# A change to a kernel

A Trainium2 kernel in raw Bass. Each change is traced through the code before it is run; then its result is given, and at the end why.

## The inputs

From the reference program:

~~~python
kernel_name = 'mk_adaln_d2_jaxref_r4_621a87'
~~~

The reference program's inputs, by name, type and shape:

~~~text
L0_attn_x: float32 [4, 1024, 256]
L0_attn_W_in: float32 [256, 1024]
L0_attn_conv_w: float32 [512, 4]
L0_attn_conv_b: float32 [512]
L0_attn_W_x: float32 [512, 33]
L0_attn_dt_w: float32 [512]
L0_attn_dt_b: float32 [512]
L0_attn_A_log: float32 [512, 16]
L0_attn_D: float32 [512]
L0_attn_W_out: float32 [512, 256]
L0_ffn_Wr: float32 [256, 8]
L0_ffn_W1: float32 [8, 256, 384]
L0_ffn_W2: float32 [8, 384, 256]
L0_ffn_W3: float32 [8, 256, 384]
L0_c: float32 [4, 256]
L0_wmod: float32 [256, 1536]
L1_attn_Wqkv: float32 [3072, 256]
L1_attn_Wo: float32 [256, 1024]
L1_ffn_gate_w: float32 [16, 256]
L1_ffn_w1: float32 [16, 256, 512]
L1_ffn_w2: float32 [16, 512, 256]
L1_c: float32 [4, 256]
L1_wmod: float32 [256, 1536]
~~~

## The kernel

This version passes the check below. Parts that the changes do not touch are left out, as marked.

~~~python
from contextlib import ExitStack
import numpy as np
import concourse.bass as bass
from concourse import mybir
ALU = mybir.AluOpType
ACT = mybir.ActivationFunctionType
F32 = mybir.dt.float32
U32, I32 = mybir.dt.uint32, mybir.dt.int32
AX_X = mybir.AxisListType.X
P = 128
B, T, E = 4, 1024, 256
TILES = B * T // P
TPB = T // P
KE = E // P
EPS_LN = 1e-5
DI, NS, DC = 512, 16, 4
MD = DI // P
CH = 512
CPB = T // CH
CT = CH // P
# ... lines 21 to 23 left out
RING_B = 2
# ... lines 25 to 27 left out
TILES0 = SLOTS0 // P
HEADS, DH = 8, 128
EXPERTS1, F1 = 16, 512
# ... lines 31 to 36 stand in the diff
class Shared:
    pass
class Semaphores:
    def __init__(self, nc, prefix):
        self.nc, self.prefix, self.taken = nc, prefix, []
    def __enter__(self):
        return self
    def __call__(self, name):
        self.taken.append(self.nc.alloc_semaphore(self.prefix + name))
        return self.taken[-1]
    def __exit__(self, *failure):
        if not any(failure):
            self.nc.clear_and_free_semaphores(self.taken)
            self.nc.all_engine_barrier()
# ... lines 51 to 57 left out
def phase_prepare(nc, d, sh):
    with ExitStack() as ctx:
        sb = lambda name, shape: ctx.enter_context(nc.sbuf_tensor(name, shape, F32))
        sem = ctx.enter_context(Semaphores(nc, "prep_"))
# ... lines 62 to 64 left out
        rows = sb("rows", [P, 2, 6, E])
# ... lines 66 to 68 left out
        c_in, wmod_in, a_in, x_in = sem("c_in"), [sem("wmod0_in"), sem("wmod1_in")], sem("a_in"), [sem(f"x{b}_in") for b in range(B)]
        small_in, c_ready, mod_done, a_exp = sem("small_in"), sem("c_ready"), sem("mod_done"), sem("a_exp")
        rows_ready, rows_out, chain = sem("rows_ready"), sem("rows_out"), sem("chain")
        ident_set, wx_set = sem("ident_set"), sem("wx_set")
        block = ctx.enter_context(nc.Block())
        @block.sync
        def _(sp):
# ... lines 76 to 95 left out
        def _(pool):
            nc.gpsimd.memset(sh.zeros[:], 0.0)
            nc.gpsimd.memset(sh.ident[:], 0.0).then_inc(ident_set, 1)
            pool.wait_ge(ident_set, 1)
            nc.gpsimd.affine_select(out=sh.ident[:], in_=sh.ident[:], compare_op=ALU.not_equal, fill=1.0, base=0,
                                    pattern=[[-1, P]], channel_multiplier=1).then_inc(ident_set, 1)
        @block.scalar
        def _(act):
            act.wait_ge(c_in, 16)
            nc.scalar.activation(c_act[:], c_t[:], ACT.Silu).then_inc(c_ready, 1)
            act.wait_ge(a_in, 16)
            nc.scalar.activation(a_log[:], a_log[:], ACT.Exp).then_inc(a_exp, 1)
        @block.tensor
        def _(pe):
            pe.wait_ge(c_ready, 1)
            for l in range(2):
                pe.wait_ge(wmod_in[l], 16)
                for n in range(3):
                    for k in range(KE):
                        last = nc.tensor.matmul(mod_ps[0:B, l, n, :], c_act[:, l, k, :], wmod[:, l, k, n * 512:(n + 1) * 512],
                                                start=(k == 0), stop=(k == KE - 1))
                last.then_inc(mod_done, 1)
        @block.vector
        def _(dve):
# ... lines 120 to 122 left out
            for l in range(2):
                dve.wait_ge(mod_done, l + 1)
                for j in range(6):
                    src = mod_ps[0:B, l, j // 2, (j % 2) * E:(j % 2 + 1) * E]
                    dst = rows[0:B, l, j, :]
# ... lines 128 to 159 left out
def load_mods(sp, d, sh, layer, part, mods_in):
    sp.dma_start(sh.mods[:], d["mod_rows"][layer, 3 * part:3 * part + 3].partition_broadcast(P)).then_inc(mods_in, 16)
def norm_rows(nc, dve, sh, half, rows, half_ready, row_ready, rows_freed):
    ring = rows.shape[1]
# ... lines 164 to 180 left out
def phase_norm_turn(nc, d, sh):
    with ExitStack() as ctx:
        sb = lambda name, shape: ctx.enter_context(nc.sbuf_tensor(f"nt_{name}", shape, F32))
        sem = ctx.enter_context(Semaphores(nc, "nt_"))
# ... lines 185 to 188 left out
        mods_in, var_ready, std_ready, chain = sem("mods_in"), sem("var_ready"), sem("std_ready"), sem("chain")
        half_ready, row_ready, turn_done, turn_copied = sem("half_ready"), sem("row_ready"), sem("turn_done"), sem("turn_copied")
        stored = [sem(f"stored{i}") for i in range(CPB)]
        block = ctx.enter_context(nc.Block())
        @block.sync
        def _(sp):
            load_mods(sp, d, sh, 0, 0, mods_in)
            with sp.Fori(0, B) as b:
                for th in range(CPB):
                    sp.wait_ge(turn_copied, b * TPB + (th + 1) * CT + 4)
                    sp.dma_start(d["h_turned"][bass.ds(b * CPB + th, 1)].rearrange("o p k t -> (o p) k t"),
                                 h_chunk[:, th]).then_inc(stored[th], 16)
            for th in range(CPB):
                sp.wait_ge(stored[th], 16 * B + 1)
        @block.scalar
        def _(act):
            act.wait_ge(var_ready, 1)
            nc.scalar.activation(sh.var[:], sh.var[:], ACT.Sqrt).then_inc(std_ready, 1)
            with act.Fori(0, B) as b:
                for j in range(TPB):
                    if j % CT == 0:
                        act.wait_ge(stored[j // CT], b * 16 + 1)
                    act.wait_ge(turn_done, b * TPB + j + 5)
                    nc.scalar.copy(h_chunk[:, j // CT, :, (j % CT) * P:(j % CT + 1) * P], turned[j % 4][:]).then_inc(turn_copied, 1)
        @block.tensor
        def _(pe):
            pe.sem_inc(turn_done, 4)
            pe.sem_inc(turn_copied, 4)
            pe.sem_inc(row_ready, 4)
            for th in range(CPB):
                pe.sem_inc(stored[th], 1)
            with pe.Fori(0, B) as b:
                for j in range(TPB):
                    pe.wait_ge(row_ready, b * TPB + j + 5)
                    pe.wait_ge(turn_copied, b * TPB + j + 1)
                    for k in range(KE):
                        last = nc.tensor.transpose(turned[j % 4][:, k, :], h_row[:, j % 4, k * P:(k + 1) * P], sh.ident[:])
                    last.then_inc(turn_done, 1)
        @block.vector
        def _(dve):
            link = link_on(dve, chain)
            finish_stats(nc, dve, link, sh, var_ready, std_ready)
            dve.wait_ge(mods_in, 16)
            norm_rows(nc, dve, sh, half, h_row, half_ready, row_ready, lambda b, j: dve.wait_ge(turn_done, b * TPB + j + 1))
# ... lines 233 to 235 left out
def phase_mamba(nc, d, sh):
    with ExitStack() as ctx:
        sb = lambda name, shape: ctx.enter_context(nc.sbuf_tensor(name, shape, F32))
        ps = lambda name, shape: ctx.enter_context(nc.psum_tensor(name, shape, F32))
        sem = ctx.enter_context(Semaphores(nc, "ss_"))
        CHUNKS, HALVES, GH = B * CPB, MD // 2, NS // 2
        HS, GS = 2 * NS, 4
        GC = HALVES * GH
        OWN = (1, 5)
        PE_GROUPS = (0, 2, 3, 1, 4, 6, 5, 7)
        OTHER = tuple(g for g in range(GH) if g not in OWN)
        NO, NV = len(OWN), len(OTHER)
        RING_DA, RING_DBX, RING_H, RING_B, RING_C = 4, 3, 6, 2, 3
# ... lines 249 to 263 left out
        y_ps = [ps(f"y_ps{i}", [P, CH]) for i in range(2)]
# ... lines 265 to 274 left out
        S = {n: sem(n) for n in names}
# ... lines 276 to 278 left out
        block = ctx.enter_context(nc.Block())
# ... lines 280 to 287 left out
            return c * GC + hf * GH + g + 1
        def hc_at(c, s):
# ... lines 290 to 296 stand in the diff
                sp.wait_ge(S["bc_copied"], c + 1)
                sp.dma_start(d["bc_rows"][c], bc_sb[0:2 * NS, :]).then_inc(S["bc_stored"], 16)
            def load_b(c, hf, g):
# ... lines 300 to 304 left out
                sp.dma_start(b_all[:, at % RING_B], d["bc_rows"][c, 2 * g:2 * g + 2].partition_broadcast(P)).then_inc(b_loaded[at % RING_B], 16)
            def load_c(c, hf, g):
# ... lines 307 to 316 left out
                sp.dma_start(c_all[:, at % RING_C], d["bc_rows"][c, NS + 2 * g:NS + 2 * g + 2].partition_broadcast(P)).then_inc(c_loaded[at % RING_C], 16)
# ... lines 318 to 321 left out
                sp.dma_start(h_in[:, p], d["h_turned"][c]).then_inc(h_loaded[p], 16)
            def fill(c, g):
# ... lines 324 to 338 stand in the diff
                    hf, g = i // GH, i % GH
                    if i == GC - 2 and c + 1 < CHUNKS:
# ... lines 341 to 354 left out
        def _(pe):
# ... lines 356 to 455 left out
        def _(act):
# ... lines 457 to 524 left out
                nc.scalar.copy(sh.x[:, tile:tile + 2, :], proj_ps[pair][:].rearrange("p (i e) -> p i e", i=2)).then_inc(S["out_added"], 1)
# ... lines 526 to 701 left out
def phase_route(nc, d, sh):
    NE = EXPERTS0
    RT = 4
    with ExitStack() as ctx:
        sb = lambda name, shape, dt=F32: ctx.enter_context(nc.sbuf_tensor(f"rt_{name}", shape, dt))
        ps = lambda name, shape: ctx.enter_context(nc.psum_tensor(f"rt_{name}", shape, F32))
        sem = ctx.enter_context(Semaphores(nc, "rt_"))
# ... lines 709 to 715 left out
        cand = sb("cand", [P, TILES, NE])
        rank = sb("rank", [P, TILES, NE])
        mask = sb("mask", [P, 2, TILES, NE])
        both = sb("both", [P, TILES, NE])
        iota_e = sb("iota_e", [P, TILES, NE])
        top = sb("top", [P, 2, TILES])
        idx = sb("idx", [P, TILES])
# ... lines 723 to 726 left out
        before = sb("before", [P, NE, TILES])
# ... lines 728 to 731 left out
        offs = sb("offs", [P, NE])
        slot = sb("slot", [P, 2, TILES])
        wsum = sb("wsum", [P, TILES])
# ... lines 735 to 745 left out
        block = ctx.enter_context(nc.Block())
        @block.sync
        def _(sp):
            load_mods(sp, d, sh, 0, 1, mods_in)
            sp.dma_start(gate_w[:], d["L0_ffn_Wr"].rearrange("(k p) n -> p k n", p=P)).then_inc(gate_in, 16)
            with sp.Fori(0, B) as b:
                for th in range(CPB):
                    sp.wait_ge(row_ready, b * TPB + (th + 1) * CT + 4)
                    sp.dma_start(h_rows[:, bass.ds(b * TPB + th * CT, CT), :], row8[:, th * CT:(th + 1) * CT, :]).then_inc(rows_copied[th], 16)
            for e in range(EXPERTS0):
                for i, name in enumerate(("L0_ffn_W1", "L0_ffn_W3")):
                    sp.dma_start(sh.w13[:, e, i], d[name][e].rearrange("(k p) f -> p k f", p=P)).then_inc(sh.e0_w_in, 16)
                sp.dma_start(sh.w2_0[:, e], d["L0_ffn_W2"][e].rearrange("(m p) f -> p m f", p=P)).then_inc(sh.e0_w_in, 16)
# ... lines 759 to 781 left out
        def _(act):
            act.wait_ge(var_ready, 1)
            nc.scalar.activation(sh.var[:], sh.var[:], ACT.Sqrt).then_inc(std_ready, 1)
            with act.Fori(0, B) as b:
                for j in range(TPB):
                    act.wait_ge(row_turned, b * TPB + j + 1 + TPB)
                    act.wait_ge(logits_done, b * TPB + j + 1)
                    nc.scalar.copy(h_tr[:, j % RT], turned[j % RT][:]).then_inc(turn_copied, 1)
                act.wait_ge(logits_done, b * TPB + TPB + RT)
                nc.scalar.copy(logits[:, bass.ds(b * TPB, TPB), :], logit_ps[:]).then_inc(logits_copied, 1)
            act.wait_ge(logits_copied, B + 1)
            act.sem_inc(score_ready, 1)
            act.wait_ge(gap_ready, 1)
            nc.scalar.activation(sh.weight[:, 1], sh.weight[:, 1], ACT.Exp).then_inc(exp_ready, 1)
# ... lines 796 to 880 left out
def phase_experts0(nc, d, sh):
    U = 4
    with ExitStack() as ctx:
        sb = lambda name, shape: ctx.enter_context(nc.sbuf_tensor(f"e0_{name}", shape, F32))
        ps = lambda name, shape: ctx.enter_context(nc.psum_tensor(f"e0_{name}", shape, F32))
        sem = ctx.enter_context(Semaphores(nc, "e0_"))
        w13, w2 = sh.w13, sh.w2_0
        xs = sb("xs", [P, U, E])
# ... lines 889 to 892 left out
        ys = sb("ys", [P, U, E])
# ... lines 894 to 897 left out
        y_ps = ps("y_ps", [P, E])
        x_in, y_out = [sem(f"x_in{i}") for i in range(U)], [sem(f"y_out{i}") for i in range(U)]
        x_turned, x_copied, h_done, silu_done, prod_done, p_turned, p_copied, y_done, y_copied = (
            sem(n) for n in "x_turned x_copied h_done silu_done prod_done p_turned p_copied y_done y_copied".split())
        block = ctx.enter_context(nc.Block())
# ... lines 903 to 912 left out
        exists = lambda j: not isinstance(j, int) or 0 <= j < TILES0
        early = lambda j, n: isinstance(j, int) and j < n
        @block.sync
        def _(sp):
# ... lines 917 to 924 left out
            def body(j, r, q):
                if exists(j + 2):
                    load(j + 2, (r + 2) % U)
                if exists(j - 2):
                    store(j - 2, (r - 2) % U)
# ... lines 930 to 937 left out
        def _(pe):
# ... lines 939 to 970 left out
            def body(j, r, q):
                hidden(j, r)
                if exists(j - 1):
                    turn_p(j - 1, (r - 1) % U)
                if exists(j + 1):
                    turn_x(j + 1, (r + 1) % U, q + (r + 1) // U)
                if exists(j - 2):
                    output(j - 2, (r - 2) % U)
# ... lines 979 to 985 left out
        def _(act):
# ... lines 987 to 1001 left out
            def body(j, r, q):
                silu(j, r)
                if exists(j + 1):
                    copy_x(j + 1, (r + 1) % U)
                if exists(j - 2):
                    copy_y(j - 2, (r - 2) % U, q - (1 if r < 2 else 0))
# ... lines 1008 to 1014 left out
        def _(dve):
            def copy_p(j, r):
                dve.wait_ge(p_turned, j + 1)
                if not early(j, 2):
                    dve.wait_ge(y_done, j - 1)
                nc.vector.tensor_copy(pt[:, r % 2], p_ps[:]).then_inc(p_copied, 1)
            def multiply(j, r):
                dve.wait_ge(silu_done, j + 1)
                if not early(j, 2):
                    dve.wait_ge(p_turned, j - 1)
                nc.vector.tensor_tensor(prod[:, r % 2], act_h[:, r % 2], g_ps[r % 2][:], ALU.mult).then_inc(prod_done, 1)
            def body(j, r, q):
                if exists(j - 1):
                    copy_p(j - 1, (r - 1) % U)
                multiply(j, r)
            tiles(dve, body)
            copy_p(TILES0 - 1, U - 1)
def phase_experts1(nc, d, sh):
    S1 = CAP1 // P
    HALF = CAP1 // 2
    with ExitStack() as ctx:
        sb = lambda name, shape: ctx.enter_context(nc.sbuf_tensor(f"e1_{name}", shape, F32))
        ps = lambda name, shape: ctx.enter_context(nc.psum_tensor(f"e1_{name}", shape, F32))
# ... lines 1038 to 1052 stand in the diff
        def experts(eng, body):
            for r in range(2):
                body(r, r, 0)
            with eng.Fori(1, EXPERTS1 // 2 - 1) as q:
                for r in range(2):
                    body(q * 2 + r, r, q)
            for r in range(2):
                body(EXPERTS1 - 2 + r, r, EXPERTS1 // 2 - 1)
        exists = lambda e: not isinstance(e, int) or e < EXPERTS1
# ... lines 1062 to 1071 stand in the diff
                one = bass.ds(e, 1)
# ... lines 1073 to 1088 stand in the diff
                if t == 0:
                    pe.wait_ge(x_in[r], q * 16 + 16)
                if not early(e, 1) or t >= 2:
                    pe.wait_ge(x_copied, e * S1 + t - 1)
# ... lines 1093 to 1095 left out
            def hidden(e, r, q):
                pe.wait_ge(x_copied, (e + 1) * S1)
                pe.wait_ge(w1_in[r], q * 16 + 16)
                for n in range(NH):
                    m, part = n // 2, n % 2
# ... lines 1101 to 1116 left out
            def body(e, r, q):
                hidden(e, r, q)
                for t in range(S1):
                    if exists(e + 1):
                        turn_x(e + 1, 1 - r, q + r, t)
                    output(e, r, q, t)
# ... lines 1123 to 1126 left out
        def _(act):
            def body(e, r, q):
                for n in range(NH):
                    m, part = n // 2, n % 2
                    act.wait_ge(h_done, e * NH + n + 1)
                    if n == 0 and not early(e, 1):
                        act.wait_ge(y_done, e * S1)
                    nc.scalar.activation(hid[:, m, part * HALF:(part + 1) * HALF], h_ps[n % 4][:], ACT.Gelu).then_inc(h_act, 1)
            experts(act, body)
        @block.vector
        def _(dve):
            def copy_x(e, r, t):
                dve.wait_ge(x_turned, e * S1 + t + 1)
# ... lines 1140 to 1198 stand in the diff
    N = HEADS * TPB
    PROJECT = (1, 2, 3, 5, 6, 7)
    PAIRS, NE = TPB // 2, EXPERTS1
    PIECES = 3 * CPB
    with ExitStack() as ctx:
        sb = lambda name, shape: ctx.enter_context(nc.sbuf_tensor(f"at_{name}", shape, F32))
        ps = lambda name, shape: ctx.enter_context(nc.psum_tensor(f"at_{name}", shape, F32))
        sem = ctx.enter_context(Semaphores(nc, "at_"))
# ... lines 1207 to 1211 left out
        tmp = sb("tmp", [P, 2, E])
        rows = sb("rows", [P, 4, E])
        hidden_pos = sb("later", [P, P])
# ... lines 1215 to 1222 left out
        r_turned = gated[:].rearrange("p j (k t) -> p j k t", k=KE)
        s_ps = [ps(f"s_ps{i}", [P, T]) for i in range(2)]
        pt_ps = [ps(f"pt_ps{i}", [P, CT, P]) for i in range(2)]
# ... lines 1226 to 1232 stand in the diff
        mask = sb("mask", [P, 2, TPB, NE])
# ... lines 1234 to 1253 stand in the diff
            with eng.Fori(1, B - 1) as b:
                body(b, False, False)
            body(B - 1, False, True)
        @block.sync
        def _(sp):
            load_mods(sp, d, sh, 1, 0, S["mods_in"])
            sp.dma_start(gate0[:], d["mod_rows"][0, 5].partition_broadcast(P)).then_inc(S["mods_in"], 16)
            sp.dma_start(mods2[:], d["mod_rows"][1, 3:5].partition_broadcast(P)).then_inc(S["route_in"], 16)
# ... lines 1262 to 1267 stand in the diff
                if i >= R:
                    pool.wait_ge(S["combined"], i - R + 1)
                for k in range(2):
                    nc.gpsimd.indirect_dma_start(out=y[:, i % R, k, :], out_offset=None, in_=d["outs0"],
                                                 in_offset=bass.IndirectOffsetOnAxis(ap=sh.slot_of[:, k, i:i + 1], axis=0)
                                                 ).then_inc(gathered[i % R], 16)
# ... lines 1274 to 1277 left out
            nc.gpsimd.affine_select(out=hidden_pos[:], in_=hidden_pos[:], compare_op=ALU.is_ge, fill=-3e38, base=0,
                                    pattern=[[-1, P]], channel_multiplier=1).then_inc(S["later_set"], 1)
# ... lines 1280 to 1282 left out
            pool.wait_ge(consts, 2)
            nc.gpsimd.affine_select(out=tri[:], in_=tri[:], compare_op=ALU.is_gt, fill=0.0, base=0, pattern=[[1, P]],
                                    channel_multiplier=-1).then_inc(consts, 1)
# ... lines 1286 to 1292 stand in the diff
                pool.wait_ge(S["slots_ready"], rb + 1)
                for j in range(TPB):
                    i = rb * TPB + j
                    for k in range(2):
                        nc.gpsimd.indirect_dma_start(out=d["slots1"], out_offset=bass.IndirectOffsetOnAxis(ap=sh.slot_of[:, k, i:i + 1], axis=0),
                                                     in_=r_rows[:, j, :], in_offset=None).then_inc(S["scattered"], 16)
# ... lines 1299 to 1313 left out
        def _(pe):
# ... lines 1315 to 1341 left out
            def count_before(rb):
                pe.wait_ge(S["masks_ready"], rb + 1)
                nc.tensor.matmul(qk_ps[:, 0:TPB * NE], tri[:], both[:], start=True, stop=True)
# ... lines 1345 to 1351 stand in the diff
                def project(h, i):
                    out = piece_bank(h, i)
# ... lines 1354 to 1442 left out
        def _(act):
# ... lines 1444 to 1502 left out
        def _(dve):
# ... lines 1504 to 1517 left out
            def variance(nb, which=""):
                at = bass.ds(nb * TPB, TPB)
                stat = lambda i: sh.stats[:, at, i]
                mean, dif, var = sh.mean[:, at], sh.dif[:, at], sh.var[:, at]
# ... lines 1522 to 1534 left out
            def invert(nb, which=""):
                at = bass.ds(nb * TPB, TPB)
                dve.wait_ge(S[f"std{which}_ready"], nb + 1)
                nc.vector.reciprocal(sh.rstd[:, at], sh.var[:, at]).then_inc(S[f"rstd{which}_ready"], 1)
            def route_row(rb, j):
                tile = rb * TPB + j
# ... lines 1541 to 1552 stand in the diff
                ins.then_inc(S["pick_chain"], 1)
                dve.wait_ge(S["pick_chain"], rb * ROUTE_OPS + link_count[0])
            over = lambda a: a.rearrange("p (t o) -> p t o", o=1).broadcast_to([P, TPB, NE])
            def pick(rb, k):
                v = nc.vector
                if k == 0:
                    link_count[0] = 0
                    dve.wait_ge(S["chances_ready"], rb * PAIRS + PAIRS)
                    linked(rb, v.tensor_scalar(chances[:], chances[:], 1.0, None, ALU.add))
                    linked(rb, v.reciprocal(chances[:], chances[:]))
                values = scores if k else chances
# ... lines 1564 to 1571 stand in the diff
                    v.tensor_tensor(both[:], mask[:, 0], mask[:, 1], ALU.add).then_inc(S["masks_ready"], 1)
            def take_ranks(rb):
# ... lines 1574 to 1583 left out
                v.tensor_tensor(rank[:], in_tile, before[:].rearrange("p e t -> p t e"), ALU.add).then_inc(S["rank_taken"], 1)
            def slots(rb):
# ... lines 1586 to 1588 left out
                for k in range(2):
                    for source, dst in ((cand, slot), (rank, valid)):
                        linked(rb, v.tensor_tensor(scores[:], mask[:, k], source[:], ALU.mult))
                        linked(rb, v.tensor_reduce(dst[:, k], scores[:], AX_X, ALU.add))
                linked(rb, v.tensor_scalar(valid[:], valid[:], float(CAP1), None, ALU.is_lt))
# ... lines 1594 to 1608 stand in the diff
                    dve.wait_ge(S["rstd_ready"], nb + 1)
                dve.wait_ge(S["row_turned"], tile + 1)
                nc.vector.scalar_tensor_tensor(out=rows[:, j % 4, :], in0=sh.x[:, tile, :], scalar=sh.mean[:, bass.ds(tile, 1)],
                                               in1=sh.mods[:, 1, nb, :], op0=ALU.subtract, op1=ALU.mult).then_inc(S["half_ready"], 1)
                dve.wait_ge(S["half_ready"], tile + 1)
                nc.vector.scalar_tensor_tensor(out=rows[:, j % 4, :], in0=rows[:, j % 4, :], scalar=sh.rstd[:, bass.ds(tile, 1)],
                                               in1=sh.mods[:, 0, nb, :], op0=ALU.mult, op1=ALU.add).then_inc(S["row_ready"], 1)
            dve.wait_ge(S["mods_in"], 32)
# ... lines 1617 to 1619 left out
            invert(0)
            for j in range(TPB):
# ... lines 1622 to 1628 stand in the diff
                    dve.wait_ge(S["qk_done"], b * (HEADS * PIECES) + h * PIECES + i + 2)
                    if i == 0 and h >= 2:
# ... lines 1631 to 1634 left out
                    else:
                        dve.wait_ge(S["pv_done"], b * N + max(h - 1, 0) * TPB + 1)
                        nc.vector.tensor_copy(v[:, h % 2, (i % 2) * CT:(i % 2 + 1) * CT, :],
                                              piece_bank(h, i).rearrange("p (t f) -> p t f", t=CT)).then_inc(S["qk_ready"], 1)
# ... lines 1639 to 1647 left out
                def normalise(n):
# ... lines 1649 to 1652 left out
                    row = probs[:, n % 3, 0:(i + 1) * P]
                    nc.vector.tensor_scalar(row, row, small[:, n % 4, 3:4], None, ALU.mult).then_inc(S["normed"], 1)
# ... lines 1655 to 1657 left out
                    nc.vector.tensor_copy(attn[:, h, i * P:(i + 1) * P], o_ps[:]).then_inc(S["attn_ready"], 1)
                for i in range(PIECES):
                    take_piece(0, i)
                for n in range(N + 4):
# ... lines 1662 to 1670 left out
                    if not first_batch:
# ... lines 1672 to 1675 left out
                        if n in R_NORM:
                            route_row(b - 1, R_NORM.index(n))
# ... lines 1678 to 1684 stand in the diff
                    if n < N:
                        maximum(n)
# ... lines 1687 to 1690 left out
                for t in range(TPB):
                    tile = b * TPB + t
                    dve.wait_ge(S["out_done"], tile + 1)
                    nc.vector.tensor_tensor(gated[:, t % 2, :], bank(t)[:, 0:E], sh.mods[:, 2, b, :], ALU.mult).then_inc(S["out_added"], 1)
                    dve.wait_ge(S["out_added"], tile + 2)
                    nc.vector.tensor_tensor(sh.x[:, tile, :], sh.x[:, tile, :], gated[:, t % 2, :], ALU.add).then_inc(S["chain"], 1)
                    dve.wait_ge(S["chain"], tile + 1)
# ... lines 1698 to 1700 left out
            invert(B - 1, "2")
            for j in range(TPB):
# ... lines 1703 to 1711 stand in the diff
        sb = lambda name, shape, dt=F32: ctx.enter_context(nc.sbuf_tensor(name, shape, dt))
        sh.x = sb("x", [P, TILES, E])
        sh.mods = sb("mods", [P, 3, B, E])
        sh.ident = sb("ident", [P, P])
        sh.stats = sb("stats", [P, TILES, 6])
        sh.mean, sh.var, sh.rstd, sh.dif = (sb(name, [P, TILES]) for name in ("mean", "var", "rstd", "dif"))
        sh.slot_of = sb("slot_of", [P, 2, TILES], U32)
        sh.weight = sb("weight", [P, 2, TILES])
# ... lines 1720 to 1726 stand in the diff
            sh.w_delta = sl("w_delta", [P, MD, P])
            sh.conv_w = sl("conv_w", [P, MD, DC])
# ... lines 1729 to 1733 left out
        sh.w_qkv = sb("w_qkv", [P, KE, HEADS, 3, DH])
        sh.att_w_in = ctx.enter_context(Semaphores(nc, "aw_"))("loaded")
        with ExitStack() as second_block:
# ... lines 1737 to 1739 left out
            sh.e0_w_in = second_block.enter_context(Semaphores(nc, "ew_"))("loaded")
            phase_route(nc, d, sh)
# ... lines 1742 to 1748 stand in the diff
    "mod_rows": [2, 6, B, E],
    "h_turned": [B * CPB, P, KE, CH],
# ... lines 1751 to 1758 stand in the diff
    arrays = {n: np.ascontiguousarray(get(n)) for n in _PLAIN}
    cs = np.stack([get("L0_c"), get("L1_c")])
# ... lines 1761 to 1768 left out
def positions():
# ... lines 1770 to 1772 left out
    return np.ascontiguousarray(np.stack([np.sin(angle), np.cos(angle)], axis=-1).reshape(T, DH).T)
def declare(nc, arrays):
# ... lines 1775 to 1781 stand in the diff
    from concourse.bass_utils import run_bass_kernel_spmd
# ... lines 1783 to 1786 stand in the diff
~~~

## The check

Each version is built for the chip and then run in the instruction-level simulator with its race detector on. The run must end, and the outputs must be finite and agree with the reference within bounds. A version can fail by a data race, a semaphore race, a deadlock, NaN or inf, wrong values, a read of memory that it has not written, or a refusal by the build. The simulator fills memory that was never written with NaN and refuses most reads of bytes that still belong to an earlier tile.

## Change 1, to the kernel above

~~~diff
--- before.py
+++ after.py
@@ -31,6 +31,8 @@
 MF1 = F1 // P
 CAP1 = int(1.25 * B * T * 2 / EXPERTS1)
 SLOTS1 = EXPERTS1 * CAP1 + P
+META, OUT_ROWS = 4, B * T + P
+ROW = E + META
 FILL0, FILL1 = TILES0 // (B * CPB), EXPERTS1 * CAP1 // P // (B * CPB)
 def token_tiles(ap):
     return ap.rearrange("b (j p) e -> p (b j) e", p=P)
@@ -290,7 +292,7 @@
             return ((c * HALVES + half_of(s)) * NV + OTHER.index(group_of(s))) * GS + s % GS
         def own_to(c, hf, g):
             return (c * HALVES + hf) * NO + OWN.index(g) + 1
-        zeros_over = lambda tiles: sh.zeros[:].rearrange("p (o e) -> p o e", o=1).broadcast_to([P, tiles, E])
+        zeros_over = lambda tiles, wide: sh.zeros[:, 0:wide].rearrange("p (o e) -> p o e", o=1).broadcast_to([P, tiles, wide])
         @block.sync
         def _(sp):
             def store_rows(c):
@@ -324,15 +326,15 @@
                 rows, n, tiles = (d["slots0"], g, 3) if g < FILL0 // 3 else (d["slots1"], g - FILL0 // 3, 2)
                 first_row = c * ((FILL0 if g < FILL0 // 3 else FILL1) * P) + n * tiles * P
                 part = rows[first_row:first_row + tiles * P, :].rearrange("(a p) e -> p a e", p=P)
-                sp.dma_start(part, zeros_over(tiles)).then_inc(S["filled"], 16)
+                sp.dma_start(part, zeros_over(tiles, rows.shape[1])).then_inc(S["filled"], 16)
             def load_w(b):
                 sp.wait_ge(S["out_done"], b * CPB * 2)
                 sp.dma_start(sh.w_out[:], d["L0_attn_W_out"].rearrange("(k p) f -> p k f", p=P)).then_inc(S["w_loaded"], 16)
             load_h(0)
             load_h(1)
             store_rows(0)
-            for rows in (d["slots1"][FILL1 * P * CHUNKS:], d["outs1"][EXPERTS1 * CAP1:]):
-                sp.dma_start(rows.rearrange("(a p) e -> p a e", p=P), zeros_over(rows.shape[0] // P)).then_inc(S["filled"], 16)
+            for rows in (d["slots1"][FILL1 * P * CHUNKS:], d["out"][B * T:]):
+                sp.dma_start(rows.rearrange("(a p) e -> p a e", p=P), zeros_over(rows.shape[0] // P, rows.shape[1])).then_inc(S["filled"], 16)
             load_b(0, 0, 0)
             for c in range(CHUNKS):
                 for i in range(GC):
@@ -1038,15 +1040,21 @@
         sem = ctx.enter_context(Semaphores(nc, "e1_"))
         w1 = sb("w1", [P, 2, KE, F1])
         w2 = sb("w2", [P, 2, MF1, E])
-        xs = sb("xs", [P, 2, S1, E])
+        xs = sb("xs", [P, 2, S1, ROW])
         xt = sb("xt", [P, KE, CAP1])
         hid = sb("hid", [P, MF1, CAP1])
         ys = sb("ys", [P, 2, S1, E])
+        gate_row = sb("gate_row", [P, 2, E])
+        expert, spare = sb("expert", [P, EXPERTS1]), sb("spare", [P, 1])
+        part, row = sb("part", [P, S1]), sb("row", [P, S1])
+        weight, later = sb("weight", [P, 2, S1]), sb("later", [P, 2, B - 1, S1])
+        row_i = ctx.enter_context(nc.sbuf_tensor("e1_row_i", [P, 2, S1], U32))
         x_ps = [ps(f"x_ps{i}", [P, KE, P]) for i in range(2)]
         h_ps = [ps(f"h_ps{i}", [P, HALF]) for i in range(4)]
         y_ps = [ps(f"y_ps{i}", [P, E]) for i in range(2)]
-        w1_in, w2_in, x_in, y_out = ([sem(f"{n}{i}") for i in range(2)] for n in ("w1_in", "w2_in", "x_in", "y_out"))
-        mods_in = sem("mods_in")
+        w1_in, w2_in, x_in = ([sem(f"{n}{i}") for i in range(2)] for n in ("w1_in", "w2_in", "x_in"))
+        mods_in, consts_ready, steps_set, meta_chain, gate_chain, rows_set, added = (
+            sem(n) for n in "mods_in consts_ready steps_set meta_chain gate_chain rows_set added".split())
         x_turned, x_copied, h_done, h_act, y_done, y_copied = (sem(n) for n in "x_turned x_copied h_done h_act y_done y_copied".split())
         block = ctx.enter_context(nc.Block())
         NH = 2 * MF1
@@ -1062,10 +1070,11 @@
         early = lambda e, n: isinstance(e, int) and e < n
         @block.sync
         def _(sp):
-            load_mods(sp, d, sh, 1, 1, mods_in)
+            sp.dma_start(sh.mods[:, 2], d["mod_rows"][1, 5].partition_broadcast(P)).then_inc(mods_in, 16)
             def load(e, r, q):
                 if not early(e, 2):
                     sp.wait_ge(x_turned, (e - 1) * S1)
+                    sp.wait_ge(rows_set, e - 1)
                 sp.dma_start(xs[:, r], d["slots1"][bass.ds(e * CAP1, CAP1), :].rearrange("(t p) f -> p t f", p=P)).then_inc(x_in[r], 16)
                 if not early(e, 2):
                     sp.wait_ge(y_done, (e - 1) * S1)
@@ -1073,16 +1082,26 @@
                 sp.dma_start(w1[:, r], d["L1_ffn_w1"][one].rearrange("o (k p) f -> p (o k) f", p=P)).then_inc(w1_in[r], 16)
                 sp.dma_start(w2[:, r], d["L1_ffn_w2"][one].rearrange("o (m p) f -> p (o m) f", p=P)).then_inc(w2_in[r], 16)
             def body(e, r, q):
-                sp.wait_ge(y_copied, (e + 1) * S1)
-                sp.dma_start(d["outs1"][bass.ds(e * CAP1, CAP1), :].rearrange("(t p) f -> p t f", p=P), ys[:, r]).then_inc(y_out[r], 16)
                 if exists(e + 2):
                     load(e + 2, r, q + 1)
             load(0, 0, 0)
             load(1, 1, 0)
             experts(sp, body)
-            for r in range(2):
-                sp.wait_ge(y_out[r], 16 * (EXPERTS1 // 2))
-            sp.wait_ge(mods_in, 16)
+        @block.gpsimd
+        def _(pool):
+            nc.gpsimd.iota(expert[:], pattern=[[1, EXPERTS1]], base=0, channel_multiplier=0,
+                           allow_small_or_imprecise_dtypes=True).then_inc(consts_ready, 1)
+            nc.gpsimd.iota(spare[:], pattern=[[0, 1]], base=B * T + 1, channel_multiplier=1,
+                           allow_small_or_imprecise_dtypes=True).then_inc(consts_ready, 1)
+            def body(e, r, q):
+                for t in range(S1):
+                    if t == 0 and not early(e, 1):
+                        pool.wait_ge(added, e * (S1 * 16))
+                    pool.wait_ge(y_copied, e * S1 + t + 1)
+                    nc.gpsimd.indirect_dma_start(out=d["out"], out_offset=bass.IndirectOffsetOnAxis(ap=row_i[:, r, t:t + 1], axis=0),
+                                                 in_=ys[:, r, t, :], in_offset=None, compute_op=ALU.add).then_inc(added, 16)
+            experts(pool, body)
+            pool.wait_ge(added, EXPERTS1 * S1 * 16)
         @block.tensor
         def _(pe):
             def turn_x(e, r, q, t):
@@ -1140,59 +1159,55 @@
                 if t == 0 and not early(e, 1):
                     dve.wait_ge(h_done, e * NH)
                 nc.vector.tensor_copy(xt[:, :, t * P:(t + 1) * P], x_ps[(r + t) % 2][:]).then_inc(x_copied, 1)
+            META_OPS = 4
+            def read_meta(e, r, q):
+                meta = lambda n: xs[:, r, :, E + n]
+                dve.wait_ge(x_in[r], q * 16 + 16)
+                if not early(e, 2):
+                    dve.wait_ge(added, (e - 1) * (S1 * 16))
+                nc.vector.tensor_scalar(part[:], meta(0), 0.0, None, ALU.is_equal).then_inc(meta_chain, 1)
+                nc.vector.scalar_tensor_tensor(out=weight[:, r], in0=meta(3), scalar=expert[:, bass.ds(e, 1)], in1=meta(1),
+                                               op0=ALU.is_equal, op1=ALU.mult).then_inc(meta_chain, 1)
+                dve.wait_ge(meta_chain, e * META_OPS + 1)
+                nc.vector.scalar_tensor_tensor(out=row[:], in0=part[:], scalar=spare[:, 0:1], in1=meta(0),
+                                               op0=ALU.mult, op1=ALU.add).then_inc(meta_chain, 1)
+                dve.wait_ge(meta_chain, e * META_OPS + 2)
+                nc.vector.tensor_tensor(weight[:, r], weight[:, r], meta(2), ALU.add).then_inc(meta_chain, 1)
+                for b in range(1, B):
+                    nc.vector.tensor_scalar(later[:, r, b - 1], meta(0), float(b * T), None, ALU.is_gt)
+                dve.wait_ge(meta_chain, e * META_OPS + 4)
+                nc.vector.tensor_scalar(row_i[:, r], row[:], -1.0, None, ALU.add).then_inc(rows_set, 1)
+            def gate_rows(e, r, t):
+                g = gate_row[:, t % 2, :]
+                if t == 0:
+                    dve.wait_ge(rows_set, e + 1)
+                for b in range(1, B):
+                    before = sh.mods[:, 2, 0, :] if b == 1 else g
+                    at = e * (S1 * (B - 1)) + t * (B - 1) + b
+                    if b > 1:
+                        dve.wait_ge(gate_chain, at - 1)
+                    nc.vector.scalar_tensor_tensor(out=g, in0=sh.mods[:, 1, b, :], scalar=later[:, r, b - 1, t:t + 1], in1=before,
+                                                   op0=ALU.mult, op1=ALU.add).then_inc(gate_chain, 1)
             def body(e, r, q):
+                if exists(e + 1):
+                    read_meta(e + 1, 1 - r, q + r)
                 for t in range(S1):
+                    gate_rows(e, r, t)
                     if exists(e + 1):
                         copy_x(e + 1, 1 - r, t)
+                    dve.wait_ge(gate_chain, e * (S1 * (B - 1)) + (t + 1) * (B - 1))
                     dve.wait_ge(y_done, e * S1 + t + 1)
-                    if t == 0 and not early(e, 2):
-                        dve.wait_ge(y_out[r], q * 16)
-                    nc.vector.tensor_copy(ys[:, r, t, :], y_ps[(r + t) % 2][:]).then_inc(y_copied, 1)
+                    nc.vector.scalar_tensor_tensor(out=ys[:, r, t, :], in0=y_ps[(r + t) % 2][:], scalar=weight[:, r, t:t + 1],
+                                                   in1=gate_row[:, t % 2, :], op0=ALU.mult, op1=ALU.mult).then_inc(y_copied, 1)
+            dve.wait_ge(mods_in, 16)
+            for b in range(1, B):
+                nc.vector.tensor_tensor(sh.mods[:, 1, b, :], sh.mods[:, 2, b, :], sh.mods[:, 2, b - 1, :], ALU.subtract).then_inc(steps_set, 1)
+            dve.wait_ge(consts_ready, 2)
+            dve.wait_ge(steps_set, B - 1)
+            read_meta(0, 0, 0)
             for t in range(S1):
                 copy_x(0, 0, t)
             experts(dve, body)
-def phase_combine(nc, d, sh):
-    R = 4
-    with ExitStack() as ctx:
-        sb = lambda name, shape: ctx.enter_context(nc.sbuf_tensor(f"cb_{name}", shape, F32))
-        sem = ctx.enter_context(Semaphores(nc, "cb_"))
-        y = sb("y", [P, R, 2, E])
-        tmp = sb("tmp", [P, 2, E])
-        gathered = [sem(f"gathered{r}") for r in range(R)]
-        x_ready, chain = sem("x_ready"), sem("chain")
-        out_stored = sem("out_stored")
-        block = ctx.enter_context(nc.Block())
-        @block.gpsimd
-        def _(pool):
-            for i in range(TILES):
-                if i >= R:
-                    pool.wait_ge(x_ready, i - R + 1)
-                for k in range(2):
-                    nc.gpsimd.indirect_dma_start(out=y[:, i % R, k, :], out_offset=None, in_=d["outs1"],
-                                                 in_offset=bass.IndirectOffsetOnAxis(ap=sh.slot_of[:, k, i:i + 1], axis=0)
-                                                 ).then_inc(gathered[i % R], 16)
-        @block.vector
-        def _(dve):
-            with dve.Fori(0, B) as b:
-                for j in range(TPB):
-                    tile, r, t = b * TPB + j, j % R, tmp[:, j % 2, :]
-                    dve.wait_ge(gathered[r], b * (32 * TPB // R) + 32 * (j // R + 1))
-                    nc.vector.tensor_scalar(t, y[:, r, 0, :], sh.weight[:, 0, bass.ds(tile, 1)], None, ALU.mult).then_inc(chain, 1)
-                    dve.wait_ge(chain, tile * 3 + 1)
-                    nc.vector.scalar_tensor_tensor(out=t, in0=y[:, r, 1, :], scalar=sh.weight[:, 1, bass.ds(tile, 1)], in1=t,
-                                                   op0=ALU.mult, op1=ALU.add).then_inc(chain, 1)
-                    dve.wait_ge(chain, tile * 3 + 2)
-                    nc.vector.tensor_tensor(t, t, sh.mods[:, 2, b, :], ALU.mult).then_inc(chain, 1)
-                    dve.wait_ge(chain, tile * 3 + 3)
-                    nc.vector.tensor_tensor(sh.x[:, tile, :], sh.x[:, tile, :], t, ALU.add).then_inc(x_ready, 1)
-        @block.sync
-        def _(sp):
-            out = token_tiles(d["out"])
-            parts = TILES // CT
-            for i in range(parts):
-                sp.wait_ge(x_ready, (i + 1) * CT)
-                sp.dma_start(out[:, i * CT:(i + 1) * CT], sh.x[:, i * CT:(i + 1) * CT]).then_inc(out_stored, 16)
-            sp.wait_ge(out_stored, 16 * parts)
 def phase_attention(nc, d, sh):
     R = 2
     SCALE = float(1.0 / np.sqrt(np.float32(DH)))
@@ -1226,7 +1241,8 @@
         o_ps = ps("o_ps", [P, P])
         qk_ps = ps("qk_ps", [P, CH])
         mods2 = sb("mods2", [P, 2, B, E])
-        r_rows = sb("r_rows", [P, TPB, E])
+        r_rows = sb("r_rows", [P, TPB, ROW])
+        token = sb("token", [P, TILES])
         gate_w = sb("gate_w", [P, KE, NE])
         tri, ones = sb("tri", [P, P]), sb("ones", [P, P])
         chances, cand, rank, both, iota_e, scores = (sb(n, [P, TPB, NE]) for n in "chances cand rank both iota_e scores".split())
@@ -1234,20 +1250,20 @@
         run_on, plus, before = (sb(n, [P, NE, TPB]) for n in "run_on plus before".split())
         so_far, offs, spare = sb("so_far", [P, NE]), sb("offs", [P, NE]), sb("spare", [P, 1])
         top, slot, valid = (sb(n, [P, 2, TPB]) for n in "top slot valid".split())
-        idx, wsum = sb("idx", [P, TPB]), sb("wsum", [P, TPB])
+        idx, wsum = sb("idx", [P, 2, TPB]), sb("wsum", [P, TPB])
         gathered = [sem(f"gathered{r}") for r in range(R)]
         names = ("route_in stats2_in stats2_chain var2_ready std2_ready rstd2_ready r_half_ready r_row_ready r_turned_done "
                  "r_turn_copied logits_done chances_ready pick_chain masks_ready ranked rank_taken consts_ready slots_ready scattered rows_left "
                  "mods_in pos_in w_o_in combine_chain combined stats_in stats_chain var_ready std_ready rstd_ready half_ready row_ready row_turned "
                  "h_copied later_set qk_done qk_ready scored masked max_taken bias_ready exp_done inverted "
-                 "normed turned0 turned1 copied0 copied1 pv_done attn_ready out_done out_added chain").split()
+                 "x_stored normed turned0 turned1 copied0 copied1 pv_done attn_ready out_done out_added chain").split()
         S = {n: sem(n) for n in names}
         block = ctx.enter_context(nc.Block())
         ADD = tuple(1 + 3 * j for j in range(TPB))
         VAR, ROOT, INVERT = ADD[-1] + 2, ADD[-1] + 4, ADD[-1] + 6
         R_NORM, R_PAIR = tuple(INVERT + 1 + 2 * j for j in range(TPB)), tuple(N // 2 + 4 * p for p in range(PAIRS))
         PICK, RANK = (R_PAIR[-1] + 2, R_PAIR[-1] + 4), N - 12
-        SLOTS = (RANK + 1, RANK + 2, RANK + 3)
+        SLOTS = (RANK, RANK + 1, RANK + 2)
         NORM, TURN, COPY = N - 11, N - 8, N - 7
         def batches(eng, body):
             body(0, True, False)
@@ -1262,6 +1278,11 @@
             sp.dma_start(gate_w[:], d["gate_wT"].rearrange("(k p) n -> p k n", p=P)).then_inc(S["route_in"], 16)
             sp.dma_start(pos[:], d["posT"]).then_inc(S["pos_in"], 16)
             sp.dma_start(w_o[:], d["woT"].rearrange("(h p) e -> p h e", p=P)).then_inc(S["w_o_in"], 16)
+            for b in range(B):
+                sp.wait_ge(S["chain"], (b + 1) * TPB)
+                rows_out = d["out"][b * T:(b + 1) * T].rearrange("(j p) e -> p j e", p=P)
+                sp.dma_start(rows_out, sh.x[:, b * TPB:(b + 1) * TPB]).then_inc(S["x_stored"], 16)
+            sp.wait_ge(S["x_stored"], 16 * B)
         @block.gpsimd
         def _(pool):
             def fetch(i):
@@ -1286,7 +1307,8 @@
             nc.gpsimd.memset(run_on[:, :, 0:1], 0.0).then_inc(consts, 1)
             nc.gpsimd.memset(ones[:], 1.0).then_inc(consts, 1)
             nc.gpsimd.memset(so_far[:], 0.0).then_inc(consts, 1)
-            for dst, pattern, base, step in ((iota_e, [[0, TPB], [1, NE]], 0, 0), (offs, [[CAP1, NE]], 0, 0), (spare, [[0, 1]], NE * CAP1, 1)):
+            for dst, pattern, base, step in ((iota_e, [[0, TPB], [1, NE]], 0, 0), (offs, [[CAP1, NE]], 0, 0), (spare, [[0, 1]], NE * CAP1, 1),
+                                             (token, [[P, TILES]], 1, 1)):
                 nc.gpsimd.iota(dst[:], pattern=pattern, base=base, channel_multiplier=step,
                                allow_small_or_imprecise_dtypes=True).then_inc(consts, 1)
             def scatter(rb):
@@ -1345,7 +1367,7 @@
                 nc.tensor.matmul(qk_ps[:, TPB * NE:2 * TPB * NE], ones[:], both[:], start=True, stop=True).then_inc(S["ranked"], 1)
             pe.sem_inc(S["rows_left"], 1)
             pe.wait_ge(S["route_in"], 32)
-            pe.wait_ge(S["consts_ready"], 9)
+            pe.wait_ge(S["consts_ready"], 10)
             for j in range(TPB):
                 turn_rows(0, j)
             def batch(b, first_batch, last_batch):
@@ -1541,12 +1563,12 @@
                 if j == 0:
                     dve.wait_ge(S["rstd2_ready"], rb + 1)
                     dve.wait_ge(S["rows_left"], rb + 1)
-                nc.vector.scalar_tensor_tensor(out=r_rows[:, j, :], in0=sh.x[:, tile, :], scalar=sh.mean[:, bass.ds(tile, 1)],
+                nc.vector.scalar_tensor_tensor(out=r_rows[:, j, 0:E], in0=sh.x[:, tile, :], scalar=sh.mean[:, bass.ds(tile, 1)],
                                                in1=mods2[:, 1, rb, :], op0=ALU.subtract, op1=ALU.mult).then_inc(S["r_half_ready"], 1)
                 dve.wait_ge(S["r_half_ready"], tile + 1)
-                nc.vector.scalar_tensor_tensor(out=r_rows[:, j, :], in0=r_rows[:, j, :], scalar=sh.rstd[:, bass.ds(tile, 1)],
+                nc.vector.scalar_tensor_tensor(out=r_rows[:, j, 0:E], in0=r_rows[:, j, 0:E], scalar=sh.rstd[:, bass.ds(tile, 1)],
                                                in1=mods2[:, 0, rb, :], op0=ALU.mult, op1=ALU.add).then_inc(S["r_row_ready"], 1)
-            ROUTE_OPS = 37
+            ROUTE_OPS = 38
             link_count = [0]
             def linked(rb, ins):
                 link_count[0] += 1
@@ -1564,8 +1586,8 @@
                 linked(rb, v.tensor_reduce(top[:, k], values[:], AX_X, ALU.max))
                 linked(rb, v.tensor_tensor(cand[:], values[:], over(top[:, k]), ALU.is_lt))
                 linked(rb, v.scalar_tensor_tensor(out=cand[:], in0=cand[:], scalar=float(NE), in1=iota_e[:], op0=ALU.mult, op1=ALU.add))
-                linked(rb, v.tensor_reduce(idx[:], cand[:], AX_X, ALU.min))
-                linked(rb, v.tensor_tensor(mask[:, k], iota_e[:], over(idx[:]), ALU.is_equal))
+                linked(rb, v.tensor_reduce(idx[:, k], cand[:], AX_X, ALU.min))
+                linked(rb, v.tensor_tensor(mask[:, k], iota_e[:], over(idx[:, k]), ALU.is_equal))
                 if k == 0:
                     linked(rb, v.scalar_tensor_tensor(out=scores[:], in0=mask[:, 0], scalar=-3e38, in1=chances[:], op0=ALU.mult, op1=ALU.add))
                 else:
@@ -1594,15 +1616,18 @@
                 linked(rb, v.scalar_tensor_tensor(out=slot[:], in0=slot[:], scalar=spare[:, 0:1], in1=valid[:], op0=ALU.subtract, op1=ALU.mult))
                 linked(rb, v.tensor_scalar(slot[:], slot[:], spare[:, 0:1], None, ALU.add))
                 v.tensor_copy(sh.slot_of[:, :, bass.ds(rb * TPB, TPB)], slot[:]).then_inc(S["slots_ready"], 1)
+                assert link_count[0] == ROUTE_OPS, link_count[0]
             def weights(rb):
                 v = nc.vector
+                meta = lambda n: r_rows[:, :, E + n]
                 linked(rb, v.tensor_tensor(wsum[:], top[:, 0], top[:, 1], ALU.add))
+                linked(rb, v.tensor_copy(meta(0), token[:, bass.ds(rb * TPB, TPB)]))
                 linked(rb, v.tensor_scalar(wsum[:], wsum[:], 1e-6, None, ALU.add))
+                linked(rb, v.tensor_copy(meta(3), idx[:, 0]))
                 linked(rb, v.reciprocal(wsum[:], wsum[:]))
-                for k in range(2):
-                    linked(rb, v.tensor_tensor(top[:, k], top[:, k], wsum[:], ALU.mult))
-                    linked(rb, v.tensor_tensor(sh.weight[:, k, bass.ds(rb * TPB, TPB)], top[:, k], valid[:, k], ALU.mult))
-                assert link_count[0] == ROUTE_OPS, link_count[0]
+                linked(rb, v.tensor_tensor(meta(2), top[:, 1], wsum[:], ALU.mult))
+                linked(rb, v.tensor_tensor(meta(1), top[:, 0], wsum[:], ALU.mult))
+                linked(rb, v.tensor_tensor(meta(1), meta(1), meta(2), ALU.subtract))
             def normalise_rows(nb, j):
                 tile = nb * TPB + j
                 if j == 0:
@@ -1622,7 +1647,7 @@
                 normalise_rows(0, j)
             dve.wait_ge(S["pos_in"], 16)
             dve.wait_ge(S["route_in"], 32)
-            dve.wait_ge(S["consts_ready"], 9)
+            dve.wait_ge(S["consts_ready"], 10)
             dve.wait_ge(S["later_set"], 2)
             def batch(b, first_batch, last_batch):
                 def take_piece(h, i):
@@ -1678,7 +1703,7 @@
                         if n in PICK:
                             pick(b - 1, PICK.index(n))
                         if n in SLOTS:
-                            (take_ranks, slots, weights)[SLOTS.index(n)](b - 1)
+                            (weights, take_ranks, slots)[SLOTS.index(n)](b - 1)
                     if not last_batch:
                         if NORM <= n < NORM + TPB:
                             normalise_rows(b + 1, n - NORM)
@@ -1703,9 +1728,9 @@
                 route_row(B - 1, j)
             pick(B - 1, 0)
             pick(B - 1, 1)
+            weights(B - 1)
             take_ranks(B - 1)
             slots(B - 1)
-            weights(B - 1)
 def program(nc, d):
     sh = Shared()
     with ExitStack() as ctx:
@@ -1720,7 +1745,7 @@
         sh.owner_i = sb("owner_i", [P, TILES0], I32)
         with ExitStack() as first_block:
             sl = lambda name, shape: first_block.enter_context(nc.sbuf_tensor(name, shape, F32))
-            sh.zeros = sl("zeros", [P, E])
+            sh.zeros = sl("zeros", [P, ROW])
             sh.w_in = sl("w_in", [P, KE, 2 * DI])
             sh.w_out = sl("w_out", [P, MD, E])
             sh.w_x = sl("w_x", [P, MD, 1 + 2 * NS])
@@ -1742,7 +1767,6 @@
             phase_experts0(nc, d, sh)
         phase_attention(nc, d, sh)
         phase_experts1(nc, d, sh)
-        phase_combine(nc, d, sh)
 _PLAIN = ["L0_attn_x", "L0_attn_W_in", "L0_attn_conv_w", "L0_attn_W_x", "L0_attn_A_log", "L0_attn_W_out", "L0_wmod", "L1_wmod",
           "L0_ffn_Wr", "L0_ffn_W1", "L0_ffn_W2", "L0_ffn_W3", "L1_ffn_w1", "L1_ffn_w2"]
 _SCRATCH = {
@@ -1751,8 +1775,7 @@
     "bc_rows": [B * CPB, 2 * NS, CH],
     "slots0": [SLOTS0, E],
     "outs0": [SLOTS0, E],
-    "slots1": [SLOTS1, E],
-    "outs1": [SLOTS1, E],
+    "slots1": [SLOTS1, ROW],
 }
 def lay_out(inputs):
     get = lambda n: np.asarray(inputs[n])
@@ -1775,7 +1798,7 @@
     d = {n: nc.dram_tensor(n, list(a.shape), F32, kind="ExternalInput").ap() for n, a in arrays.items()}
     for n, shape in _SCRATCH.items():
         d[n] = nc.dram_tensor(n, shape, F32).ap()
-    d["out"] = nc.dram_tensor("out", [B, T, E], F32, kind="ExternalOutput").ap()
+    d["out"] = nc.dram_tensor("out", [OUT_ROWS, E], F32, kind="ExternalOutput").ap()
     return d
 def kernel(**inputs):
     import concourse.bacc as bacc
@@ -1783,4 +1806,4 @@
     nc = bacc.Bacc("TRN2", target_bir_lowering=False, num_devices=1)
     arrays = lay_out(inputs)
     program(nc, declare(nc, arrays))
-    return run_bass_kernel_spmd(nc, [arrays], core_ids=[0]).results[0]["out"]
+    return run_bass_kernel_spmd(nc, [arrays], core_ids=[0]).results[0]["out"][:B * T].reshape(B, T, E)
~~~

### Trace

1. Hunks in order.
- Constants: `ROW` = 260, `OUT_ROWS` = 4224; `CAP1` = 640, `S1` = 5.
- Mamba fills: `zeros_over` takes a width; the spare fill goes to `out[4096:]` instead of `outs1`.
- `phase_experts1`: `xs` 260 wide; new `gate_row`, `expert`, `spare`, `part`, `row`, `weight`, `later`, `row_i`; `y_out` removed, seven semaphore names on the new line.
- SP: loads only `mods[:, 2]`, waits `rows_set`, no longer stores `ys`.
- New Pool block: two iotas, indirect scatter-add into `out`.
- DVE: `read_meta`, `gate_rows`, weighted write of `ys`. `phase_combine` removed.
- Attention: `r_rows` 260 wide, `token`, `idx` per k, `x_stored`, `SLOTS` one earlier, SP stores `sh.x` to `out`, `consts_ready` 10, `ROUTE_OPS` 38, `weights` before `take_ranks`.
- `zeros`, `slots1` widened, `outs1` dropped, `out` two-dimensional.

2. Fills. `sh.zeros` is [128, 260] and `memset(sh.zeros[:], 0.0)` covers it. Widths are 256 for `slots0` and `out[4096:]`, 260 for `slots1`. The number of `filled` increments is unchanged. Rows 4096..4223 of `out` are zero before any add. Empty slots carry meta 0.

3. `ROUTE_OPS`. The old `weights` linked 3 + 4 = 7 ops, the new one links 8, so 37 becomes 38. `slots` is now last and holds the assert. `weights` no longer reads `valid`, so running it before `slots` reads nothing unwritten. It reads `top` and `idx[:, 0]`, written in `pick` under `linked` waits.

4. Timing of `weights`. N = 64, `ADD[-1]` = 22, `INVERT` = 28, `R_NORM` = 29..43, `R_PAIR` = 32..44, `PICK` = (46, 48), `RANK` = 52, `SLOTS` = 52, 53, 54. `take_ranks` stays at 53; `slots` moves from 54 to 54. Can the meta writes hit `r_rows` while the previous batch's scatter reads it? `route_row(rb, 0)` at n = 29 waits `rows_left >= rb + 1` earlier on the same DVE stream, so n = 52 lies behind that wait. The incrementer of `rows_left` behind the scatter is left out. The scatter waits `slots_ready`, raised after all eight linked meta ops have been waited for. The PE turn of `r_rows` is left out.

5. Constants. A fourth iota makes 10, and both waiters are updated. `token[p, i]` = 1 + 128·i + p, the token row plus one, largest 4096, exact in fp32.

6. Store of `sh.x`. For b = 0 SP waits `chain >= 8`, for b = 3 `chain >= 32`; the printed add raises `chain` once per tile, matching `wait_ge(S["chain"], tile + 1)`. After that, printed lines only read those tiles (`route_row`). `x_stored >= 64` closes the phase before the clear and barrier, so the adds of the next phase land on stored rows.

7. SP in `phase_experts1`. The removed `wait_ge(y_copied, …)` and `y_out` waits guarded `ys`; step 9 finds the replacement. `load(e)` for e = 2 waits `x_turned >= 5` and `rows_set >= 1`, raised by the last op of `read_meta(0)`. That op follows `meta_chain >= 4`, which covers the four incrementing readers of `xs` meta. The three `later` ops read `meta(0)` with no increment of their own and sit before the `rows_set` op on the same queue. Does `rows_set` cover them? The Trainium skill, "PSUM — Partial Sum Buffer", states that the VectorE queue is strict FIFO and that an attached increment fires on completion. That supports the order for this cross-engine reuse. For e = 15, `rows_set >= 14` is `read_meta(13)`, the same slot 1. `mods_in` is now waited by DVE.

8. `meta_chain` counts. Expert e raises 4e+1..4e+4. The wait for 4e+1 orders `part` before `row`; 4e+2 orders the first `weight` write before the add; 4e+4 orders `row` before `row_i`. Each wait value is met by increments of DVE alone, in queue order. Writes after reads on single buffers: `part` of e+1 follows the wait 4e+4, past its reader (4e+3). `row` of e+1 overwrites what the `row_i` op of e read. For e+1 ≥ 2 the order runs `gate_rows(e-1, …)`, whose wait on `rows_set` is only `>= e`, so `body(e)` starts with `read_meta(e+1)` while `rows_set >= e+1` is waited only afterwards, in `gate_rows(e, r, 0)`.

9. Is that `row` overwrite ordered? For e+1 = 1: `read_meta(0)` ends with the read of `row`; five `copy_x(0,0,t)` follow, then `read_meta(1)`. Its waits are `x_in[1] >= 16` and `meta_chain >= 5`; 5 is raised by a DVE op issued after the `row_i` op, so completion of a later op on the same FIFO stands between them. That closes it as far as in-order completion holds. For e ≥ 2, `added >= (e-1)·80` means the adds of experts 0..e-2 are complete, freeing `row_i[:, r]`, written later in `read_meta(e)`, and `ys[:, r]`, written in `body(e)`. This replaces `y_out`.

10. `added` as a shared DMA semaphore. Each expert issues five DMAs, 80 counts. Pool waits `added >= 80·e` before issuing expert e. DVE waits 80·(e-1) in `read_meta(e)`, at the head of `body(e-1)`. Could increments of expert e-1 fill that count? They need `y_copied` from `body(e-1)`, which comes after the wait, so only experts up to e-2 can meet it. The final wait is 1280. No cycle forms: adds of e-2 need only `body(e-2)`, already issued.

11. Gate and weight values. `later[b-1]` is meta0 > 1024·b; token row 1023 gives 1024, false; row 1024 gives 1025, true. The sum telescopes to the batch's gate. `gate_chain` runs 15 per expert; e = 0, t = 0 gives `at` 1, 2, 3 and the consumer waits 3; e = 15, t = 4 ends at 240. `gate_row[t % 2]` at t = 4 and the next t = 0 share slot 0: the reader raises `y_copied`, and the overwrite comes after `read_meta` and its chain waits. At t+2 the wait on `gate_chain` for t+1 lies between. The weight is (w0−w1)·[idx0 = e] + w1. Overflowed tokens go to spare slots never loaded.

12. Overlap among the five adds of one expert. An empty slot has meta0 = 0, so `row` = 4097 + p and `row_i` = 4096 + p. Within one DMA indices are unique: tokens are distinct, spares differ per partition. Across t they are not. Total assignments are 8192 over 16 experts, mean 512 against capacity 640, so some expert holds at most 512; with fewer than 512, tiles 3 and 4 both have empty slots at the same p. Both DMAs then read-modify-write `out[4096 + p]`. Between them Pool waits only `y_copied`; `added` is waited at `t == 0` alone. The Trainium skill, "DMA: Bandwidth & Descriptors", states that two DMAs on one queue are unordered and that an accumulating DMA beside another access of the same bytes must wait for the earlier one's semaphore. No line supplies that wait. Only exactly 512 on every expert would avoid it.

13. Legality. Accumulation is issued from GpSimd, as required. The `ys` op has one PSUM input and SBUF operands from partition 0. Space grows by about 2.5 KiB per phase; totals cannot be formed.

14. Weighing. Counts, waits and values close. The reuses of steps 7 and 9 rest on FIFO order and are possible reports only. The unordered adds on the spare rows occur at the first expert with under 512 tokens; values there are discarded, so outputs would agree, but the accesses overlap with nothing ordering them. The forecast is a data race on `out`.

Verdict before the run: it fails with a data race (chance of passing: 35 in 100).

### Result

The version failed with a data race.

~~~text
RaceCondition: Single-core race (core 0)
READ(out) without proper synchronization with prior op WRITE(out) that updates e1_added to 64, but this READ only waited on e1_added >= 0 since its last clear or decrement (116 increments before that are not counted). Both are SDMA packets (numbered per (queue, engine) ring, over the whole run, in the order their producers registered them): prior is packet #195 on SWDGE queue 0 (qPoolDynamic) engine 9; current is packet #196 on SWDGE queue 0 (qPoolDynamic) engine 9: same ring (engine 9), but no packet from #195 up to (not including) #196 carries DMB, and a bit on the later packet itself orders [cut]
Prior Instruction I-22064 :  PL DMACopy out=[dt.float32@out_set:[[256, 4224], [1, 256]]] in=[dt.float32@e1_ys_set+768:[[2560, 128], [1, 256]], dt.uint32@e1_row_i_set+3:[[10, 128], [1, 1]], R[Pool_last_index_22062]] queue=qPoolDynamic mode=Copy oob_is_err=True cce_op=AluOpType.add single_packet=False ant_dge_precooked=False  update:S[e1_added]+=16
Current Instruction I-22068 :  PL DMACopy out=[dt.float32@out_set:[[256, 4224], [1, 256]]] in=[dt.float32@e1_ys_set+1024:[[2560, 128], [1, 256]], dt.uint32@e1_row_i_set+4:[[10, 128], [1, 1]], R[Pool_last_index_22066]] queue=qPoolDynamic mode=Copy oob_is_err=True cce_op=AluOpType.add single_packet=False ant_dge_precooked=False  update:S[e1_added]+=16
~~~

## Trying a fix

Step 12 found it. `e1_added` reaching 64 marks the fourth add of expert 0; offsets +768/+3 and +1024/+4 make the pair `t` = 3 and 4, and the later read waited only for 0. The message is cut. Every add needs a wait for all earlier ones.

~~~diff
--- before.py
+++ after.py
@@ -1096,6 +1096,6 @@
             def body(e, r, q):
                 for t in range(S1):
-                    if t == 0 and not early(e, 1):
-                        pool.wait_ge(added, e * (S1 * 16))
+                    if t > 0 or not early(e, 1):
+                        pool.wait_ge(added, e * (S1 * 16) + t * 16)
                     pool.wait_ge(y_copied, e * S1 + t + 1)
                     nc.gpsimd.indirect_dma_start(out=d["out"], out_offset=bass.IndirectOffsetOnAxis(ap=row_i[:, r, t:t + 1], axis=0),
~~~

Before add (e, t) exactly 5e + t adds were issued, so the wait 16(5e + t) covers each completely, including shared spare rows. The largest such wait is 1264; the closing 1280 stays. Earlier adds depend only on `y_copied` increments already due, so no cycle forms, and no space is added. The remaining risk is a later fault in the unreached experts, such as the reuse of `xs` behind `rows_set`. Chance of passing: 85 in 100.

The patched version failed with a data race.

~~~text
RaceCondition: Single-core race (core 0)
WRITE(e1_gate_row) without proper synchronization with prior op READ(e1_gate_row) which is DVE instruction #4469, but this WRITE is only synchronized with DVE instructions through #4467.
Prior Instruction I-23407 : DVE TensorScalarPtr wait:S[e1_y_done]>=75 out=[dt.float32@e1_ys_set+1024:[[2560, 128], [1, 256]]] in=[dt.float32@e1_y_ps0_set:[[256, 128], [1, 256]], dt.float32@e1_weight_set+4:[[10, 128], [1, 1]], dt.float32@e1_gate_row_set:[[512, 128], [1, 256]]] op0=AluOpType.mult reverse0=False op1=AluOpType.mult reverse1=False apply_transpose=False is_tensor_scalar_addr=False is_scalar_tensor_tensor=True is_tensor_tensor_scan=False negate_second_output=False  update:S[e1_y_copied]++1
[cut]
~~~

### A second try, on top of the first

The first fault is gone; one it hid now shows. The prior read waits `y_done` 75 = 14·5 + 5: it is the `ys` write of expert 14, `t` = 4, reading `gate_row` slot 0. The message is cut after it; the unsynchronized write is likely `gate_rows` of expert 15, `t` = 0. For earlier experts `read_meta(e + 1)` stands between, and its `meta_chain` waits follow a later DVE instruction. In `body(15)`, `exists(16)` is false, so only `rows_set >= 16` remains, raised before that read. Step 9's chain-wait argument, used in step 11, lacks this last turn. Change 1's `gate_rows` needs a wait for all `ys` writes of the expert before: `y_copied >= e * S1`. At `t` > 0 the `gate_chain` waits of the preceding tile already order the reuse.

~~~diff
--- before.py
+++ after.py
@@ -1182,4 +1182,6 @@
                 if t == 0:
                     dve.wait_ge(rows_set, e + 1)
+                    if not early(e, 1):
+                        dve.wait_ge(y_copied, e * S1)
                 for b in range(1, B):
                     before = sh.mods[:, 2, 0, :] if b == 1 else g
~~~

For expert 15 the wait is 75, exactly the increments of experts 0 to 14, so it covers the message's read before the first gate write. DVE itself raises `y_copied` and has issued those operations already, so no cycle forms. No count or space changes. What remains is little unreached code: the rest of expert 15, the final waits, and the comparison of values, where step 11 found the weights and gates correct. Chance of passing: 86 in 100.

The patched version passed the check.

The run confirms that both waits together pass the check and end both reports; on a chip the version was not run. The first hunk was run alone: it ended the first report and brought out the second. The second hunk was not run without the first. The patch cures the fault. Contrary to "Every add needs a wait for all earlier ones", adds on disjoint rows need none; a separate block of spare rows per tile would also do. The overlap among one expert's adds is given up.

## Why change 1 failed

The deciding rule is from the Trainium skill, "DMA: Bandwidth & Descriptors": a shared queue or engine does not order two DMAs, and an accumulating DMA beside another access of the same bytes waits for the earlier one's semaphore. Before the change each expert stored its own rows of `outs1` with one plain DMA, and `phase_combine` only gathered them, so no store read or repeated a row.

The second report has another rule: the check wants even a reuse on VectorE, where a write that does not itself read the buffer follows an earlier reader, proven by a wait that rests on the increment of a VectorE compute instruction at or after the earlier reader, or by an explicit drain. `gate_row` is new in the change.

On a chip an addition to a spare row could be lost, but `[:B * T]` drops those rows, so the returned output is unharmed.

On a chip. Only the checker objects to this; by the code and the pages no harm to the result on a chip follows (not run).

The trace in hindsight. Step 12 decided the first report, naming tiles 3 and 4.

Step 11 missed the second: "the overwrite comes after `read_meta` and its chain waits" is false for expert 15, whose body has no `read_meta` because `exists(16)` is false. Its `gate_chain` counts do hold. The patched version keeps the reuses of steps 7 and 9 as they were, so the check accepts them.

Step 4 is only ill-worded in "`take_ranks` stays at 53; `slots` moves from 54 to 54": both stay, and `weights` moves from 55 to 52. It also rested on left-out `rows_left` lines. Step 13 is false in "Space grows by about 2.5 KiB per phase": that holds for `phase_experts1` alone; the printed growth in `phase_attention` (`r_rows`, `token`, `idx`) is 288 bytes a partition.

To carry over. When a combine step becomes indirect accumulate-DMAs into one tensor, check whether indices repeat within one DMA or across DMAs that can be in flight together, spare rows for empty slots included, and whether each DMA that may share a row with an earlier one waits for that DMA's full semaphore count. When a buffer's reuse leans on waits inside a conditional call, check every turn where that call is skipped, such as the last.
